# Two-layer block: shared and routed experts, linear attention, latent attention, quantised FFN

A Trainium2 kernel in Tile, and a series of changes to it. Each change is traced through the code, then its result is given.

The kernel keeps 2048 tokens in `x_res` and processes them in four blocks of 512; most matmuls use float32r high and low halves through `mm3`. A main generator (shared experts, then routed experts, then the second layer's feed-forward) is interleaved by `_emit` with side generators that normalise, route, dequantise weights and compute latent attention. `_emit` fixes only the order in which instructions are emitted: `p` sums the costs that the main generator yields, and each side has a step count and a time window. Tile dependencies then order producers and consumers across engines and DMAs, but only for a write that is emitted before its read. Tags such as `s1`, `A` and `XA` share a fixed number of slots, so the emission order also decides which tiles are alive together.

## The inputs

The reference program's inputs, by name, type and shape:

~~~text
L0_attn_x: float32 [8, 256, 256]
L0_attn_Wq: float32 [256, 256]
L0_attn_Wk: float32 [256, 256]
L0_attn_Wv: float32 [256, 256]
L0_attn_Wo: float32 [256, 256]
L0_ffn_gate_w: float32 [8, 256]
L0_ffn_shared_wg: float32 [352, 256]
L0_ffn_shared_wu: float32 [352, 256]
L0_ffn_shared_wd: float32 [256, 352]
L0_ffn_exp_wg: float32 [8, 176, 256]
L0_ffn_exp_wu: float32 [8, 176, 256]
L0_ffn_exp_wd: float32 [8, 256, 176]
L1_attn_W_d_q: float32 [85, 256]
L1_attn_b_d_q: float32 [85]
L1_attn_q_norm_g: float32 [85]
L1_attn_q_norm_b: float32 [85]
L1_attn_W_u_q: float32 [256, 85]
L1_attn_b_u_q: float32 [256]
L1_attn_W_d_kv: float32 [136, 256]
L1_attn_b_d_kv: float32 [136]
L1_attn_kv_norm_g: float32 [128]
L1_attn_kv_norm_b: float32 [128]
L1_attn_W_u_kv: float32 [384, 128]
L1_attn_b_u_kv: float32 [384]
L1_attn_W_o: float32 [256, 256]
L1_attn_b_o: float32 [256]
L1_ffn_gate_W_packed: int32 [2048, 128]
L1_ffn_gate_scales: float32 [2048, 8]
L1_ffn_up_W_packed: int32 [2048, 128]
L1_ffn_up_scales: float32 [2048, 8]
L1_ffn_down_W_packed: int32 [256, 1024]
L1_ffn_down_scales: float32 [256, 64]
~~~

## The kernel

This version passes the check below.

~~~python
from contextlib import ExitStack
import numpy as np
import concourse.bass as bass
import concourse.tile as tile
from concourse import mybir
from concourse._compat import with_exitstack
F32 = mybir.dt.float32
F32R = mybir.dt.float32r
F16 = mybir.dt.float16
BF16 = mybir.dt.bfloat16
I32 = mybir.dt.int32
U8 = mybir.dt.uint8
FP8E5 = mybir.dt.float8e5
AF = mybir.ActivationFunctionType
ALU = mybir.AluOpType
AX = mybir.AxisListType
PSUM = bass.MemoryType.PSUM
DRAM = bass.MemoryType.DRAM
NT = 16
NB = 4
NE = 8
NSLOT = 39
EPS = 1e-5
def _emit(main, sides):
    st = [[g, n, t0, t1, 0, True] for g, n, t0, t1 in sides]
    p = 0.0
    for c in main:
        p += c
        for e in st:
            while e[5] and p >= e[2] and e[4] < e[1] * min(1.0, (p - e[2]) / (e[3] - e[2])):
                e[4] += 1
                e[5] = next(e[0], None) is not None
    for e in st:
        for _ in e[0]:
            pass
def _chain(*gens):
    for g in gens:
        yield from g
S2, S1 = 18, 13
@with_exitstack
def tile_model(ctx: ExitStack, tc: tile.TileContext, a: dict, out: bass.AP):
    nc = tc.nc
    keep = ctx.enter_context(tc.tile_pool(name="keep", bufs=1))
    work = ctx.enter_context(tc.tile_pool(name="work", bufs=2))
    psum = ctx.enter_context(tc.tile_pool(name="psum", bufs=2, space=PSUM))
    dram = ctx.enter_context(tc.tile_pool(name="dram", bufs=1, space=DRAM))
    def f(ap):
        return ap.bitcast(F32)
    def s2(name, shape=(128, 512), dt=F32):
        return work.tile(list(shape), dt, name=name, tag="s2", bufs=S2)
    def s1(name, shape=(128, 256), dt=F32):
        return work.tile(list(shape), dt, name=name, tag="s1", bufs=S1)
    def s0(name, shape, dt):
        return work.tile(list(shape), dt, name=name, tag="s0", bufs=8)
    def bank(tag, shape=(128, 512)):
        return psum.tile(list(shape), F32, name="ps" + tag, tag=tag, bufs={"A": 3, "G": 3, "Y": 2}[tag])
    def load(pool, name, dtype=F32, tag=None):
        t = pool.tile(list(a[name].shape), dtype, name=name, tag=tag or name)
        nc.sync.dma_start(out=t, in_=a[name])
        return t
    def mm3(ps, lhs, rhs, start, stop):
        nc.tensor.matmul(ps, lhsT=lhs[0], rhs=rhs[0], start=start, stop=False)
        nc.tensor.matmul(ps, lhsT=lhs[0], rhs=rhs[1], start=False, stop=False)
        nc.tensor.matmul(ps, lhsT=lhs[1], rhs=rhs[0], start=False, stop=stop)
    def split(hi, lo, src, lo_eng, hi_eng=None):
        if hi_eng is nc.vector:
            nc.vector.tensor_copy(hi, src)
        else:
            nc.scalar.copy(hi, src)
        if lo_eng is nc.gpsimd:
            nc.gpsimd.tensor_tensor(lo, src, f(hi), ALU.subtract)
        else:
            nc.vector.tensor_tensor(lo, src, f(hi), ALU.subtract)
    def center(dst, src):
        st = work.tile([128, 6], F32, name="st", tag="st", bufs=4)
        nc.vector.bn_stats(st, src)
        mv = work.tile([128, 2], F32, name="mv", tag="mv", bufs=4)
        nc.vector.bn_aggr(mv, st)
        rs = work.tile([128, 2], F32, name="rs", tag="rs", bufs=4)
        nc.gpsimd.tensor_scalar(rs[:, 0:1], mv[:, 1:2], EPS, None, ALU.add)
        nc.gpsimd.tensor_tensor(rs[:, 1:2], rs[:, 0:1], neghalf, ALU.pow)
        nc.vector.tensor_scalar(dst, src, mv[:, 0:1], rs[:, 1:2], ALU.subtract, ALU.mult)
    x_res = keep.tile([128, NT, 256], F32, name="x_res")
    xv = a["x"].rearrange("(t p) h -> p t h", p=128)
    outv = out.rearrange("(t p) h -> p t h", p=128)
    for i in range(2):
        nc.sync.dma_start(out=x_res[:, 2 * i : 2 * i + 2, :], in_=xv[:, 2 * i : 2 * i + 2, :])
    ident = load(keep, "ident")
    neghalf = keep.tile([128, 1], F32, name="neghalf")
    nc.gpsimd.memset(neghalf, -0.5)
    w12 = keep.tile([128, 2, NT], F32, name="w12")
    slot = keep.tile([128, 2, NT], I32, name="slot")
    tok = keep.tile([128, NSLOT], I32, name="tok")
    eidx = keep.tile([1, NSLOT], I32, name="eidx")
    xn_d = dram.tile([2048, 256], F32, name="xn_d")
    ys_d = dram.tile([NSLOT * 128, 256], F32, name="ys_d")
    wgu_d = dram.tile([2, 2, 128, 2, 1024], F32, name="wgu_d")
    wd_d = dram.tile([8, 128, 2, 2, 256], F32, name="wd_d")
    dq_d = dram.tile([NB, 96, 16, 512], BF16, name="dq_d")
    dk_d = dram.tile([NB, 96, 16, 512], BF16, name="dk_d")
    big = ctx.enter_context(tc.tile_pool(name="big", bufs=1))
    def region(tag, shape, dt=F32R, bufs=1):
        return big.tile(list(shape), dt, name="r" + tag, tag=tag, bufs=bufs)
    def xT_tile(tag):
        return region(tag, [128, 2, 2, 512], bufs=2)
    early = ExitStack()
    rt = early.enter_context(tc.tile_pool(name="rt", bufs=1, side="right"))
    wr1 = region("R1", [128, 4352])
    gu = [wr1[:, 1408 * x : 1408 * x + 1408].rearrange("p (k m) -> p k m", k=2) for x in range(2)]
    sd = [wr1[:, 2816 + 768 * x : 2816 + 768 * x + 768].rearrange("p (c h) -> p c h", c=3) for x in range(2)]
    gw = rt.tile([128, 2, 2, 8], F32R, name="gw")
    rw_raw = s1("raw", (128, 2, 8))
    nc.sync.dma_start(out=rw_raw, in_=a["w_rt"])
    split(gw[:, :, 0, :], gw[:, :, 1, :], rw_raw, nc.vector)
    graw = {}
    for c in range(2):
        for k in range(2):
            raw = s2("raw", (128, 352))
            nc.sync.dma_start(out=raw, in_=a["w_shgu"][:, k, 352 * c : 352 * c + 352])
            graw[k, c] = raw
    def shared_gu_split(c):
        for k in range(2):
            split(gu[0][:, k, 352 * c : 352 * c + 352], gu[1][:, k, 352 * c : 352 * c + 352], graw[k, c], nc.vector if c == 0 else nc.gpsimd)
    for b in range(1, NB):
        nc.sync.dma_start(out=x_res[:, 4 * b : 4 * b + 4, :], in_=xv[:, 4 * b : 4 * b + 4, :])
    def shared_down_weights():
        for c in range(3):
            raw = s1("raw")
            nc.sync.dma_start(out=raw, in_=a["w_shd"][:, c])
            split(sd[0][:, c], sd[1][:, c], raw, nc.gpsimd)
            yield 1
    revi = load(rt, "revi")
    first0 = load(rt, "first0")
    ut = load(rt, "ut", F16)
    iot = load(rt, "iot", F16)
    jio = load(rt, "jio", F16)
    ids = load(rt, "ids")
    jrow = load(rt, "jrow")
    ones = rt.tile([128, NE], F32, name="ones")
    nc.vector.memset(ones, 1.0)
    onesh = rt.tile([128, 128], F16, name="onesh")
    nc.vector.memset(onesh, 1.0)
    lg = rt.tile([128, NT, NE], F32, name="lg")
    eg = [region(f"G{x}", [128, 5632]) for x in range(2)]
    egv = [e.rearrange("p (e k m) -> p e k m", e=NE, k=2) for e in eg]
    ed = [region(f"D{x}", [128, 4096]) for x in range(2)]
    edv = [e.rearrange("p (e k m) -> p e k m", e=NE, k=2) for e in ed]
    def routed_weights():
        for e in range(NE):
            for k in range(2):
                raw = s2("raw", (128, 352))
                nc.sync.dma_start(out=raw, in_=a["w_egu"][:, e, k])
                split(egv[0][:, e, k], egv[1][:, e, k], raw, nc.gpsimd)
                yield 0.3
            raw = s2("raw", (88, 2, 256))
            nc.sync.dma_start(out=raw, in_=a["w_ed"][:, e])
            split(edv[0][:88, e], edv[1][:88, e], raw, nc.gpsimd)
            yield 0.3
    xT = {}
    def norm_block(b, first):
        x_ = xT_tile("XA" if not first or b < 2 else "XB")
        xT[(first, b)] = (x_[:, 0], x_[:, 1])
        tps = [bank("A"), bank("A")]
        for i in range(4):
            t = 4 * b + i
            xn = s1("xn")
            center(xn, x_res[:, t, :])
            if first:
                nc.sync.dma_start(out=xn_d[128 * t : 128 * t + 128, :], in_=xn)
            for k in range(2):
                src = xn[:, 128 * k : 128 * k + 128]
                if not first:
                    src = xn.rearrange("p (h two) -> p two h", two=2)[:, k, :]
                nc.tensor.transpose(tps[k][:, 128 * i : 128 * i + 128], src, ident)
            yield 0.22
        for k in range(2):
            split(x_[:, 0, k, :], x_[:, 1, k, :], tps[k], nc.vector)
        if first:
            yield 0.0
            lp = bank("A")
            for k in range(2):
                nc.tensor.matmul(lp[:16], lhsT=gw[:, k].rearrange("p x e -> p (x e)"), rhs=x_[:, 0, k, :], start=k == 0, stop=False)
                nc.tensor.matmul(lp[:8], lhsT=gw[:, k, 0, :], rhs=x_[:, 1, k, :], start=False, stop=k == 1)
            l16 = s2("l16", (16, 512))
            nc.scalar.copy(l16, lp[:16])
            yield 0.86
            lt = bank("A", (128, 4, 2, 8))
            for i in range(4):
                nc.tensor.transpose(lt[:, i].rearrange("p x e -> p (x e)"), l16[:, 128 * i : 128 * i + 128], ident[:16, :16])
            lo8 = s1("lo8", (128, 4, 8))
            nc.vector.tensor_copy(lo8, lt[:, :, 1, :])
            nc.vector.tensor_tensor(lg[:, 4 * b : 4 * b + 4, :], lt[:, :, 0, :], lo8, ALU.add)
            yield 0.2
    def proj(ps, w, c0, m, xt):
        for k in range(2):
            mm3(ps[:m], (w[0][:, k, c0 : c0 + m], w[1][:, k, c0 : c0 + m]), (xt[0][:, k, :], xt[1][:, k, :]), k == 0, k == 1)
    hT = {}
    def shared_up(b):
        xt = xT[(True, b)]
        hT[b] = []
        for c in range(3):
            m = 96 if c == 2 else 128
            g = bank("G")
            proj(g, gu, 128 * c, m, xt)
            sg = s2("sg")
            nc.scalar.activation(sg[:m], g[:m], AF.Silu)
            yield 1.3
            u = bank("G")
            proj(u, gu, 352 + 128 * c, m, xt)
            nc.vector.tensor_tensor(sg[:m], sg[:m], u[:m], ALU.mult)
            hh, hl = s2("hh", dt=F32R), s2("hl", dt=F32R)
            split(hh[:m], hl[:m], sg[:m], nc.gpsimd)
            hT[b].append((hh, hl))
            yield 1.3
    def shared_down(b):
        for i in range(4):
            sl = slice(128 * i, 128 * i + 128)
            yp = bank("Y")
            for c in range(3):
                m = 96 if c == 2 else 128
                mm3(yp[:, :256], [h[:m, sl] for h in hT[b][c]], [w[:m, c] for w in sd], c == 0, c == 2)
            t = 4 * b + i
            nc.vector.tensor_tensor(x_res[:, t, :], x_res[:, t, :], yp[:, :256], ALU.add)
            yield 1.0
    def routing():
        shp = [128, NT, NE]
        def T(name, dt=F32, s=shp):
            return rt.tile(s, dt, name=name)
        revb = revi.unsqueeze(1).to_broadcast(shp)
        ex = T("ex")
        nc.scalar.activation(ex, lg, AF.Exp, scale=-1.0)
        nc.vector.tensor_scalar(ex, ex, 1.0, None, ALU.add)
        sc = T("sc")
        nc.vector.reciprocal(sc, ex)
        yield 0.4
        ms, ohs = [], []
        cur = sc
        for k in range(2):
            m = T(f"m{k}", s=[128, NT])
            nc.vector.tensor_reduce(m, cur, AX.X, ALU.max)
            eq = rt.tile(shp, F32, name="eq", tag="tmp", bufs=2)
            nc.vector.tensor_tensor(eq, cur, m.unsqueeze(2).to_broadcast(shp), ALU.is_equal)
            yield 0.4
            nc.vector.tensor_tensor(eq, eq, revb, ALU.mult)
            r1 = T(f"r1{k}", s=[128, NT])
            nc.vector.tensor_reduce(r1, eq, AX.X, ALU.max)
            yield 0.4
            oh = T(f"oh{k}")
            nc.vector.tensor_tensor(oh, r1.unsqueeze(2).to_broadcast(shp), revb, ALU.is_equal)
            if k == 0:
                cur = T("s2")
                nc.vector.scalar_tensor_tensor(cur, oh, -2.0, sc, ALU.mult, ALU.add)
            ms.append(m)
            ohs.append(oh)
            yield 0.4
        pick = T("pick", F16)
        nc.vector.tensor_tensor(pick, ohs[0], ohs[1], ALU.add)
        pickf = pick.rearrange("p i e -> p (i e)")
        rank = bank("A", (128, NT, NE))
        nc.tensor.matmul(rank.rearrange("p i e -> p (i e)"), lhsT=ut, rhs=pickf, start=True, stop=True)
        cntp = bank("A", (128, NT, NE))
        nc.tensor.matmul(cntp.rearrange("p i e -> p (i e)"), lhsT=onesh, rhs=pickf, start=True, stop=True)
        wsum = T("wsum", s=[128, NT])
        nc.vector.tensor_tensor(wsum, ms[0], ms[1], ALU.add)
        nc.vector.tensor_scalar(wsum, wsum, 1e-20, None, ALU.add)
        rw = T("rw", s=[128, NT])
        nc.vector.reciprocal(rw, wsum)
        for k in range(2):
            nc.vector.scalar_tensor_tensor(w12[:, k, :], ms[k], 2.5, rw, ALU.mult, ALU.mult)
        yield 0.4
        cnt = T("cnt", s=[128, NE, NT])
        nc.vector.tensor_copy(cnt, cntp.rearrange("p i e -> p e i"))
        inc = T("inc", s=[128, NE, NT])
        nc.vector.tensor_tensor_scan(
            inc.rearrange("p e i -> p (e i)"), first0, cnt.rearrange("p e i -> p (e i)"), 0.0, ALU.mult, ALU.add
        )
        yield 0.4
        exc = T("exc", s=[128, NE, NT])
        nc.vector.tensor_tensor(exc, inc, cnt, ALU.subtract)
        nti = T("nti", I32, [128, NE])
        nc.vector.tensor_scalar(nti, inc[:, :, NT - 1], 127.0, None, ALU.add)
        nc.vector.tensor_scalar(nti, nti, 7, None, ALU.logical_shift_right)
        ntf = T("ntf", s=[128, NE])
        nc.vector.tensor_copy(ntf, nti)
        yield 0.4
        cum = T("cum", s=[128, NE])
        nc.vector.tensor_tensor_scan(cum, ones, ntf, 0.0, ALU.mult, ALU.add)
        base = T("base", s=[128, NE])
        nc.vector.tensor_tensor(base, cum, ntf, ALU.subtract)
        nc.vector.scalar_tensor_tensor(
            exc, base.unsqueeze(2).to_broadcast([128, NE, NT]), 128.0, exc, ALU.mult, ALU.add
        )
        yield 0.4
        pos = T("pos")
        nc.vector.tensor_tensor(pos, rank, exc.rearrange("p e i -> p i e"), ALU.add)
        slf = T("slf", s=[128, 2, NT])
        for k in range(2):
            pk = rt.tile(shp, F32, name="pk", tag="tmp", bufs=2)
            nc.vector.tensor_tensor(pk, pos, ohs[k], ALU.mult)
            nc.vector.tensor_reduce(slf[:, k, :], pk, AX.X, ALU.add)
            yield 0.4
        nc.vector.tensor_copy(slot, slf)
        rmi = T("rmi", I32, [128, 2, NT])
        nc.vector.tensor_scalar(rmi, slot, 127, None, ALU.bitwise_and)
        sji = T("sji", I32, [128, 2, NT])
        nc.vector.tensor_scalar(sji, slot, 7, None, ALU.logical_shift_right)
        rm = T("rm", F32, [128, 2, NT])
        nc.vector.tensor_copy(rm, rmi)
        sj = T("sj", F32, [128, 2, NT])
        nc.vector.tensor_copy(sj, sji)
        yield 0.4
        le = s2("le", (1, NSLOT, NE))
        nc.vector.tensor_tensor(
            le, cum[0:1].unsqueeze(1).to_broadcast([1, NSLOT, NE]),
            jrow[0:1].unsqueeze(2).to_broadcast([1, NSLOT, NE]), ALU.is_le,
        )
        ef = rt.tile([1, NSLOT], F32, name="ef")
        nc.vector.tensor_reduce(ef, le, AX.X, ALU.add)
        nc.vector.tensor_scalar(eidx, ef, float(NE - 1), None, ALU.min)
        yield 0.4
        tokp = bank("A", (128, NSLOT))
        for k in range(2):
            for i in range(NT):
                mo = rt.tile([128, 128], F16, name="mo", tag="mo", bufs=4)
                nc.vector.tensor_scalar(mo, iot, rm[:, k, i : i + 1], None, ALU.is_equal)
                no = rt.tile([128, NSLOT], F16, name="no", tag="no", bufs=4)
                nc.vector.tensor_scalar(no, jio, sj[:, k, i : i + 1], ids[:, i : i + 1], ALU.is_equal, ALU.mult)
                nc.tensor.matmul(tokp, lhsT=mo, rhs=no, start=k == 0 and i == 0, stop=k == 1 and i == NT - 1)
                yield 0.2
        nc.vector.tensor_copy(tok, tokp)
        yield 0.1
    def dequant(pname, sname, i, dst, direct=False):
        pk = s2("pk", dt=I32)
        nc.sync.dma_start(out=pk, in_=a[pname][:, i])
        sb = s2("sb")
        nc.sync.dma_start(out=sb, in_=a[sname][:, i])
        p8 = s0("p8", (128, 512), U8)
        nc.vector.tensor_copy(p8, pk.bitcast(U8).rearrange("p (n b) -> p n b", b=4)[:, :, 0])
        p32 = p8.bitcast(I32)
        yield 0.3
        for par in range(2):
            c1 = s0("c1", (128, 128), I32)
            c2 = s0("c2", (128, 128), I32)
            if par == 0:
                nc.vector.tensor_scalar(c1, p32, 1, 0x0E0E0E0E, ALU.logical_shift_left, ALU.bitwise_and)
                nc.vector.tensor_scalar(c2, p32, 4, -0x7F7F7F80, ALU.logical_shift_left, ALU.bitwise_and)
            else:
                nc.vector.tensor_scalar(c1, p32, 3, 0x0E0E0E0E, ALU.logical_shift_right, ALU.bitwise_and)
                nc.vector.tensor_scalar(c2, p32, -0x7F7F7F80, None, ALU.bitwise_and)
            nc.vector.tensor_tensor(c1, c1, c2, ALU.bitwise_or)
            w = s2("wdq")
            nc.vector.scalar_tensor_tensor(w, c1.bitcast(FP8E5), 16384.0, sb, ALU.mult, ALU.mult)
            yield 0.5
            if direct:
                split(dst(0, par), dst(1, par), w, nc.gpsimd)
                yield 0.5
                continue
            wh, wl = s2("wh", dt=F32R), s2("wl", dt=F32R)
            split(wh, wl, w, nc.gpsimd)
            for x, t in ((0, wh), (1, wl)):
                d, tv = dst(x, par), f(t)
                if len(d.shape) == 3:
                    tv = tv.rearrange("p (c h) -> p c h", h=256)
                nc.sync.dma_start(out=d, in_=tv)
            yield 0.5
    def dequant_d(i):
        return dequant(
            "down_p", "down_s", i, lambda x, par: wd_d[2 * i : 2 * i + 2, :, x, par, :].rearrange("c p h -> p c h")
        )
    def dequant_gu(m, i):
        n = ("gate", "up")[m]
        if i < 2:
            return dequant(n + "_p", n + "_s", i, lambda x, par: wgu_d[m, x, :, par, 512 * i : 512 * i + 512])
        return dequant(
            n + "_p", n + "_s", i, lambda x, par: wgu[m][x][:, par, 512 * i : 512 * i + 512], True
        )
    def moe():
        st = {}
        def gather(j):
            xg = s1("xg")
            nc.gpsimd.indirect_dma_start(
                out=xg, out_offset=None, in_=xn_d[:, :],
                in_offset=bass.IndirectOffsetOnAxis(ap=tok[:, j : j + 1], axis=0),
            )
            st[j] = {"xg": xg}
        def xpose(j):
            tp = bank("A", (128, 256))
            for k in range(2):
                nc.tensor.transpose(tp[:, 128 * k : 128 * k + 128], st[j]["xg"][:, 128 * k : 128 * k + 128], ident)
            gh, gl = s1("gh", dt=F32R), s1("gl", dt=F32R)
            split(gh, gl, tp, nc.vector)
            st[j]["g"] = (gh, gl)
        def up(j):
            ev = nc.tensor.value_load(eidx[0:1, j : j + 1], min_val=0, max_val=NE - 1)
            st[j]["ev"] = ev
            gp = bank("G", (128, 352))
            for k in range(2):
                mm3(
                    gp, [g[:, 128 * k : 128 * k + 128] for g in st[j]["g"]],
                    [w[:, bass.ds(ev, 1), k, :] for w in egv], k == 0, k == 1,
                )
            h = s1("h", (128, 176))
            nc.scalar.activation(h, gp[:, 0:176], AF.Silu)
            nc.vector.tensor_tensor(h, h, gp[:, 176:352], ALU.mult)
            st[j]["h"] = h
        def hpose(j):
            hp = bank("A", (128, 256))
            for k in range(2):
                nc.tensor.transpose(hp[:88, 128 * k : 128 * k + 128], st[j]["h"][:, 88 * k : 88 * k + 88], ident)
            hh, hl = s1("hh", dt=F32R), s1("hl", dt=F32R)
            split(hh[:88], hl[:88], hp[:88], nc.vector)
            st[j]["hT"] = (hh, hl)
        def down(j):
            ev = st[j]["ev"]
            yp = bank("Y", (128, 256))
            for k in range(2):
                mm3(
                    yp, [h[:88, 128 * k : 128 * k + 128] for h in st[j]["hT"]],
                    [w[:88, bass.ds(ev, 1), k, :] for w in edv], k == 0, k == 1,
                )
            ys = s1("ys")
            nc.scalar.copy(ys, yp)
            nc.sync.dma_start(out=ys_d[128 * j : 128 * j + 128, :], in_=ys)
            del st[j]
        for j in range(3):
            gather(j)
        xpose(0)
        for j in range(NSLOT + 1):
            if j < NSLOT:
                up(j)
                yield 0.95
            if j + 3 < NSLOT:
                gather(j + 3)
            if j + 1 < NSLOT:
                xpose(j + 1)
            if j > 0:
                down(j - 1)
            yield 0.86
            if j < NSLOT:
                hpose(j)
            yield 0.22
    def attn_weights():
        w = region("R1", [128, 4096])
        at = [w[:, 2048 * x : 2048 * x + 2048].rearrange("p (m k e) -> p m k e", m=4, k=2) for x in range(2)]
        for m in range(4):
            raw = s2("raw", (128, 2, 256))
            nc.sync.dma_start(out=raw, in_=a["w_att"][:, m])
            split(at[0][:, m], at[1][:, m], raw, nc.gpsimd)
        return at
    def combine(t):
        for k in range(2):
            yg = s1("yg")
            nc.gpsimd.indirect_dma_start(
                out=yg, out_offset=None, in_=ys_d[:, :],
                in_offset=bass.IndirectOffsetOnAxis(ap=slot[:, k, t : t + 1], axis=0),
            )
            nc.vector.scalar_tensor_tensor(
                x_res[:, t, :], yg, w12[:, k, t : t + 1], x_res[:, t, :], ALU.mult, ALU.add
            )
    def lin_attn(at, one):
        vT = {}
        def out_proj(b):
            for i in range(4):
                sl = slice(128 * i, 128 * i + 128)
                yp = bank("Y", (128, 256))
                for ec in range(2):
                    mm3(yp, [v[:, sl] for v in vT[b][ec]], [w[:, 3, ec, :] for w in at], ec == 0, ec == 1)
                t = 4 * b + i
                nc.vector.tensor_tensor(x_res[:, t, :], x_res[:, t, :], yp, ALU.add)
                yield 0.65
        for b in range(NB):
            vT[b] = []
            for ec in range(2):
                combine(4 * b + 2 * ec)
                ps = [None] * 3
                for m in (1, 2, 0):
                    ps[m] = bank("G")
                    proj(ps[m], [w[:, m] for w in at], 128 * ec, 128, xT[(True, b)])
                    if m == 1:
                        kv = s2("kv")
                        nc.scalar.copy(kv, ps[1])
                    elif m == 2:
                        nc.vector.tensor_tensor(kv, kv, ps[2], ALU.mult)
                        cs = s2("cs")
                        for s in range(2):
                            sl = slice(256 * s, 256 * s + 256)
                            nc.vector.tensor_tensor_scan(cs[:, sl], one.to_broadcast([128, 256]), kv[:, sl], 0.0, ALU.mult, ALU.add)
                    else:
                        nc.vector.scalar_tensor_tensor(cs, cs, 0.0625, ps[0], ALU.mult, ALU.mult)
                        vh, vl = s2("vh", dt=F32R), s2("vl", dt=F32R)
                        split(vh, vl, cs, nc.gpsimd)
                        vT[b].append((vh, vl))
                    yield 1.3
                combine(4 * b + 2 * ec + 1)
                if ec == 0 and b > 0:
                    yield from out_proj(b - 1)
        yield from out_proj(NB - 1)
    for _ in norm_block(0, True):
        pass
    shared_gu_split(0)
    shared_gu_split(1)
    _emit(
        _chain(
            shared_up(0), shared_up(1), shared_down(0), shared_up(2), shared_down(1),
            shared_up(3), shared_down(2), shared_down(3),
        ),
        [
            (_chain(*[norm_block(b, True) for b in range(1, NB)]), 21, 0.5, 9.0),
            (shared_down_weights(), 3, 6.0, 12.0),
            (routing(), 49, 10.0, 36.0),
            (routed_weights(), 24, 4.0, 46.0),
        ],
    )
    early.close()
    at = attn_weights()
    one = keep.tile([128, 1], F32, name="one")
    nc.gpsimd.memset(one, 1.0)
    _emit(moe(), [(_chain(*[dequant_gu(m, i) for i in range(2) for m in range(2)], dequant_d(0)), 25, 2.0, 76.0)])
    late = ctx.enter_context(tc.tile_pool(name="late", bufs=1, side="right"))
    v_aug = late.tile([128, 4, 16, 32], F32, name="v_aug")
    nc.gpsimd.memset(v_aug, 0.0)
    nc.gpsimd.memset(v_aug[:, :, :, 16:17], 1.0)
    wgu = []
    wdc = []
    def ffn_weights():
        for m, tg in ((0, "G"), (1, "D")):
            pair = []
            for x in range(2):
                t = region(f"{tg}{x}", [128, 5632 if m == 0 else 4096])
                v = t[:, 0:4096].rearrange("p (k n) -> p k n", k=2)
                nc.sync.dma_start(out=f(v[:, :, 0:1024]), in_=wgu_d[m, x])
                pair.append(v)
                if m == 0:
                    wdc.append(t[:, 4096:5120].rearrange("p (x q h) -> p x q h", x=2, q=2))
            wgu.append(pair)
    done = [0] * NT
    def finish(t):
        done[t] += 1
        if done[t] == 2:
            nc.sync.dma_start(out=outv[:, t, :], in_=x_res[:, t, :])
    def ffn():
        pend = []
        yps = {}
        def down(b, ci, ih, il):
            w = wdc[(ci // 2) % 2]
            for i in range(4):
                sl = slice(128 * i, 128 * i + 128)
                o = yps[b][i // 2][:, i % 2, :]
                r = [w[:, x, ci % 2, :] for x in range(2)]
                nc.tensor.matmul(o, lhsT=ih[:, sl], rhs=r[0], start=ci == 0 and i % 2 == 0, stop=False)
                nc.tensor.matmul(o, lhsT=ih[:, sl], rhs=r[1], start=False, stop=False)
                nc.tensor.matmul(o, lhsT=il[:, sl], rhs=r[0], start=False, stop=ci == 15 and i % 2 == 1)
                yield 0.33
            if ci == 15:
                for i in range(4):
                    t = 4 * b + i
                    nc.vector.tensor_tensor(x_res[:, t, :], x_res[:, t, :], yps[b][i // 2][:, i % 2, :], ALU.add)
                    finish(t)
        for b in range(NB):
            xt = xT[(False, b)]
            for ci in range(16):
                if ci == 2:
                    yps[b] = [bank("Y", (128, 2, 256)) for _ in range(2)]
                if ci % 2 == 0:
                    nc.sync.dma_start(out=f(wdc[(ci // 2) % 2]), in_=wd_d[ci // 2])
                g = bank("G")
                for k in range(2):
                    cs = slice(128 * ci, 128 * ci + 128)
                    mm3(g, [w[:, k, cs] for w in wgu[0]], (xt[0][:, k, :], xt[1][:, k, :]), k == 0, k == 1)
                    yield 0.65
                gc, g2 = s2("gc"), s2("g2")
                nc.scalar.copy(gc, g)
                nc.scalar.activation(g2, g, AF.Square)
                nc.vector.scalar_tensor_tensor(g2, g2, 1.0 / 0.044715, gc, ALU.add, ALU.mult)
                nc.scalar.activation(g2, g2, AF.Tanh, scale=0.7978845608028654 * 0.044715)
                u = bank("G")
                for k in range(2):
                    mm3(u, [w[:, k, cs] for w in wgu[1]], (xt[0][:, k, :], xt[1][:, k, :]), k == 0, k == 1)
                    yield 0.65
                nc.vector.scalar_tensor_tensor(g2, g2, 1.0, gc, ALU.add, ALU.mult)
                nc.vector.scalar_tensor_tensor(gc, g2, 0.5, u, ALU.mult, ALU.mult)
                ih, il = s2("ih", dt=F32R), s2("il", dt=F32R)
                split(ih, il, gc, nc.gpsimd)
                pend.append((b, ci, ih, il))
                if len(pend) > 2:
                    yield from down(*pend.pop(0))
        for p in pend:
            yield from down(*p)
    lw = {}
    def attn1_weights():
        w = region("R1", [128, 3328])
        wdn = [w[:, 512 * x : 512 * x + 512].rearrange("p (k m) -> p k m", k=2) for x in range(2)]
        wuk = [w[:, 1024 + 384 * x : 1024 + 384 * x + 384] for x in range(2)]
        wo1 = [w[:, 1792 + 512 * x : 1792 + 512 * x + 512].rearrange("p (k m) -> p k m", k=2) for x in range(2)]
        wq = w[:85, 2816:3328].rearrange("p (x c m) -> p x c m", x=2, c=2)
        for name, ws in (("w_dn", wdn), ("w_ukv", wuk), ("w_o1", wo1)):
            sh = list(a[name].shape)
            raw = s2("raw", [sh[0], sh[1] * sh[2]])
            rv = raw.rearrange("p (k m) -> p k m", k=sh[1]) if sh[1] > 1 else raw
            nc.sync.dma_start(out=rv, in_=a[name] if sh[1] > 1 else a[name][:, 0])
            split(ws[0], ws[1], rv, nc.gpsimd)
        for n in ("bdn", "bvo", "lnp", "bqk", "csb", "cmask"):
            lw[n] = load(late, n)
        uq, csw = s2("uq", (85, 3, 128)), s2("csw", (85, 3, 128))
        nc.sync.dma_start(out=uq, in_=a["w_uq"])
        nc.sync.dma_start(out=csw, in_=a["csw"])
        nc.vector.tensor_tensor(uq, uq, csw, ALU.mult)
        nc.vector.tensor_tensor(uq[:, 1, :], uq[:, 1, :], uq[:, 2, :], ALU.add)
        split(wq[:, 0], wq[:, 1], uq[:, 0:2, :], nc.gpsimd)
        bq4 = late.tile([128, 2], F32, name="bq4")
        bqk, csb = lw["bqk"], lw["csb"]
        nc.vector.tensor_scalar(bq4[:, 0:1], bqk[:, 0:1], 0.25, None, ALU.mult)
        nc.vector.tensor_scalar(bq4[:, 1:2], bqk[:, 1:2], csb[:, 0:1], None, ALU.mult)
        nc.vector.scalar_tensor_tensor(bq4[:, 1:2], bqk[:, 2:3], csb[:, 1:2], bq4[:, 1:2], ALU.mult, ALU.add)
        lw.update(wdn=wdn, wuk=wuk, wo1=wo1, wuq=[wq[:, x] for x in range(2)], bq4=bq4)
        lw["aug"] = []
        for i in range(2):
            ag = region("XB", [128, 2, 8, 256], BF16, bufs=2)
            nc.vector.memset(ag[96:98, 1], 1.0)
            lw["aug"].append(ag)
    def split3(src, p):
        pcs = [s1(f"pc{i}", (128, 512), BF16) for i in range(3)]
        r = s2("r3")
        nc.vector.tensor_copy(pcs[0][:p], src)
        nc.vector.tensor_tensor(r[:p], src, pcs[0][:p], ALU.subtract)
        nc.scalar.copy(pcs[1][:p], r[:p])
        nc.gpsimd.tensor_tensor(pcs[2][:p], r[:p], pcs[1][:p], ALU.subtract)
        return pcs
    QS = ((0, 1, 2), (3, 4), (5,))
    KS = ((0, 3, 5), (1, 4), (2,))
    kvl = {}
    def latents(b):
        xt = xT[(False, b)]
        wdn, wuk, wuq = lw["wdn"], lw["wuk"], lw["wuq"]
        tq, tk = None, None
        cns = []
        def tr(i):
            sl = slice(128 * i, 128 * i + 128)
            nc.tensor.transpose(tq[:104, sl], cns[i][:, 0:104], ident)
            nc.tensor.transpose(tk[:, sl], cns[i][:, 128:256], ident)
        tq, tk = bank("A"), bank("A")
        for i in range(4):
            ps = bank("A", (128, 256))
            sl = slice(128 * i, 128 * i + 128)
            for k in range(2):
                mm3(ps, [x[:, k, sl] for x in xt], [w[:, k, :] for w in wdn], k == 0, k == 1)
            c = s1("c")
            nc.vector.tensor_tensor(c, ps, lw["bdn"], ALU.add)
            cn = s1("cn")
            nc.gpsimd.memset(cn[:, 85:96], 0.0)
            center(cn[:, 0:85], c[:, 0:85])
            center(cn[:, 128:256], c[:, 96:224])
            nc.vector.tensor_copy(cn[:, 96:104], c[:, 224:232])
            cns.append(cn)
            yield 0.65
            if i > 0:
                tr(i - 1)
                yield 0.22
        yield 0.0
        tr(3)
        krT = s2("krT", (8, 512))
        nc.vector.tensor_copy(krT, tq[96:104, :])
        lat = []
        lnp = lw["lnp"]
        for j, (p, src) in enumerate(((85, tq), (128, tk))):
            cl = s2("cl")
            nc.scalar.activation(cl[:p], src[:p], AF.Identity, scale=lnp[:p, 2 * j : 2 * j + 1], bias=lnp[:p, 2 * j + 1 : 2 * j + 2])
            ch, c2 = s2("ch", dt=F32R), s2("c2", dt=F32R)
            split(ch[:p], c2[:p], cl[:p], nc.vector)
            lat.append((ch[:p], c2[:p]))
        yield 0.22
        def send(dst, pcs, slots, half, bc):
            for pc, ss in zip(pcs, slots):
                for s0 in ss:
                    d = dst[b, 16 * s0 + half : 16 * s0 + half + 8]
                    if bc:
                        nc.sync.dma_start(out=d, in_=pc[:8].unsqueeze(1).to_broadcast([8, 16, 512]))
                    else:
                        nc.sync.dma_start(out=d.rearrange("d h t -> (d h) t"), in_=pc)
        send(dk_d, split3(krT, 8), KS, 8, True)
        for w, l, bias, dst, sl, half in (
            ([w[:, 0, :] for w in wuq], lat[0], lw["bq4"][:, 0:1], dq_d, QS, 0),
            ([w[:, 1, :] for w in wuq], lat[0], lw["bq4"][:, 1:2], dq_d, QS, 8),
            ([w[:, 0:128] for w in wuk], lat[1], lw["bqk"][:, 3:4], dk_d, KS, 0),
        ):
            ps = bank("A")
            mm3(ps, w, l, True, True)
            qa = s2("qa")
            nc.scalar.activation(qa, ps, AF.Identity, bias=bias)
            send(dst, split3(qa, 128), sl, half, False)
            yield 0.65
        kvl[b] = lat[1]
    def values(q):
        b = q // 2
        for i in range(2):
            ps = bank("A", (128, 256))
            o = 256 * (q % 2) + 128 * i
            mm3(ps, [x[:, o : o + 128] for x in kvl[b]], [w[:, 128:384] for w in lw["wuk"]], True, True)
            nc.vector.tensor_tensor(
                v_aug[:, 2 * (q % 2) + i, :, 0:16], ps.rearrange("p (h d) -> p h d", d=16),
                lw["bvo"][:, 0].rearrange("p (h d) -> p h d", d=16), ALU.add,
            )
            yield 1
    yT = {}
    def scores_max(n):
        b, s, hf = n // 4, n // 2 % 2, n % 2
        cmask = lw["cmask"]
        qg, kg = lw["aug"][n % 2][:, 0], lw["aug"][n % 2][:, 1]
        hs = slice(8 * hf, 8 * hf + 8)
        ts = slice(256 * s, 256 * s + 256)
        nc.sync.dma_start(out=qg[0:96], in_=dq_d[b, :, hs, ts])
        nc.sync.dma_start(out=kg[0:96], in_=dk_d[b, :, hs, ts])
        mq = work.tile([128, 2, 8], F32, name="mq", tag="mq", bufs=2)
        for _ in range(3):
            yield 1
        for qt in (1, 0):
            nk = 256 if qt else 128
            per = 512 // nk
            for h0 in range(0, 8, per):
                ps = bank("A")
                for h in range(h0, h0 + per):
                    nc.tensor.matmul(
                        ps[:, (h - h0) * nk : (h - h0 + 1) * nk],
                        lhsT=qg[0:96, h, 128 * qt : 128 * qt + 128], rhs=kg[0:96, h, 0:nk], start=True, stop=True,
                    )
                for h in range(h0, h0 + per):
                    junk = s0("junk", (128, 256), BF16)
                    nc.vector.tensor_tensor_reduce(
                        junk[:, :nk], ps[:, (h - h0) * nk : (h - h0 + 1) * nk], cmask[:, 256 - nk :],
                        1.0, -1e30, ALU.add, ALU.max, mq[:, qt, h : h + 1],
                    )
                yield 1
        yield 1
        mt = bank("A", (128, 256))
        for qt in range(2):
            nc.tensor.transpose(mt[:8, 128 * qt : 128 * qt + 128], mq[:, qt, :], ident)
        nmh, nml = s0("nmh", (8, 256), BF16), s0("nml", (8, 256), BF16)
        nc.scalar.activation(nmh, mt[:8], AF.Copy, scale=-1.0)
        nc.vector.scalar_tensor_tensor(nml, mt[:8], -1.0, nmh, ALU.mult, ALU.subtract)
        nc.sync.dma_start(out=qg[96:97], in_=nmh)
        nc.sync.dma_start(out=qg[97:98], in_=nml)
        yield 1
    def probs_values(n):
        b, s, hf = n // 4, n // 2 % 2, n % 2
        qg, kg = lw["aug"][n % 2][:, 0], lw["aug"][n % 2][:, 1]
        ysb = {}
        def keep_causal(p, m):
            nc.gpsimd.affine_select(p, p, [[0, m], [1, 128]], ALU.is_ge, 0.0, base=0, channel_multiplier=-1)
        def pv(g, pts, p1):
            o = bank("A", (128, 256))
            for x in range(4):
                h = 8 * hf + 4 * g + x
                nc.tensor.matmul(o[32 * x : 32 * x + 32, :], lhsT=v_aug[:, 2 * s, h, :], rhs=pts[x // 2][:, x % 2, :], start=True, stop=False)
            for x in range(4):
                h = 8 * hf + 4 * g + x
                nc.tensor.matmul(o[32 * x : 32 * x + 32, 128:256], lhsT=v_aug[:, 2 * s + 1, h, :], rhs=p1[:, x, :], start=False, stop=True)
            ysb[g] = s1("ysb")
            nc.scalar.copy(ysb[g], o)
        pend = None
        for g in range(2):
            pts = []
            for hp in range(2):
                ps = bank("A")
                for x in range(2):
                    h = 4 * g + 2 * hp + x
                    nc.tensor.matmul(ps[:, 256 * x : 256 * x + 256], lhsT=kg[0:98, h, 0:128], rhs=qg[0:98, h, :], start=True, stop=True)
                pt = s2("pt", (128, 2, 256))
                nc.scalar.activation(pt.rearrange("p x q -> p (x q)"), ps, AF.Exp)
                keep_causal(pt[:, :, 0:128], 2)
                pts.append(pt)
                yield 1
            ps = bank("A")
            for x in range(4):
                h = 4 * g + x
                nc.tensor.matmul(ps[:, 128 * x : 128 * x + 128], lhsT=kg[0:98, h, 128:256], rhs=qg[0:98, h, 128:256], start=True, stop=True)
            p1 = s2("p1", (128, 4, 128))
            nc.scalar.activation(p1.rearrange("p x q -> p (x q)"), ps, AF.Exp)
            keep_causal(p1, 4)
            yield 1
            if pend:
                pv(*pend)
                yield 1
            pend = (g, pts, p1)
        yield 1
        pv(*pend)
        yield 1
        yns = []
        for qt in range(2):
            yt = bank("A", (128, 256))
            for g in range(2):
                nc.tensor.transpose(yt[:, 128 * g : 128 * g + 128], ysb[g][:, 128 * qt : 128 * qt + 128], ident)
            ytv = yt.rearrange("p (h c) -> p h c", c=32)
            rz = work.tile([128, 8], F32, name="rz", tag="rz", bufs=2)
            nc.vector.reciprocal(rz, ytv[:, :, 16])
            yn = s0("yn", (128, 128), F32)
            nc.vector.tensor_tensor(
                yn.rearrange("p (h d) -> p h d", d=16), ytv[:, :, 0:16],
                rz.unsqueeze(2).to_broadcast([128, 8, 16]), ALU.mult,
            )
            yns.append(yn)
            yield 1
        tp = bank("A", (128, 256))
        for qt in range(2):
            nc.tensor.transpose(tp[:, 128 * qt : 128 * qt + 128], yns[qt], ident)
        yh, yl = s1("yh", dt=F32R), s1("yl", dt=F32R)
        split(yh, yl, tp, nc.vector)
        yT[n] = (yh, yl)
        yield 1
        if hf == 1:
            yield 1
            for qt in range(2):
                po = bank("A", (128, 256))
                sl = slice(128 * qt, 128 * qt + 128)
                for k in range(2):
                    mm3(po, [y[:, sl] for y in yT[n - 1 + k]], [w[:, k, :] for w in lw["wo1"]], k == 0, k == 1)
                t = 4 * b + 2 * s + qt
                nc.vector.tensor_tensor(x_res[:, t, :], x_res[:, t, :], po, ALU.add)
                nc.gpsimd.tensor_tensor(x_res[:, t, :], x_res[:, t, :], lw["bvo"][:, 1], ALU.add)
                finish(t)
                yield 1
    for _ in lin_attn(at, one):
        pass
    ffn_weights()
    for _ in norm_block(0, False):
        pass
    attn1_weights()
    CH = 3.92
    sides = []
    def side(g, n, t0, t1):
        sides.append((t0, (g, n, CH * t0, CH * t1)))
    side(latents(0), 14, 0.2, 4.0)
    for n in range(16):
        o = 3.4 * n
        side(scores_max(n), 12, 4.5 + o, 7.4 + o)
        side(probs_values(n), 15 if n % 2 else 12, 8.2 + o, 11.2 + o)
    for q in range(8):
        side(values(q), 2, 6.8 * q + 1.4 + 3.0, 6.8 * q + 7.0)
    for b in range(1, NB):
        side(norm_block(b, False), 5, 13.6 * b - 6.0, 13.6 * b - 2.0)
        side(latents(b), 14, 13.6 * b - 2.0, 13.6 * b + 3.6)
    side(dequant_d(1), 5, 0.2, 2.5)
    side(_chain(dequant_gu(0, 2), dequant_gu(1, 2)), 10, 2.5, 7.0)
    side(dequant_d(2), 5, 5.0, 7.0)
    side(_chain(dequant_gu(0, 3), dequant_gu(1, 3)), 10, 7.0, 11.0)
    side(dequant_d(3), 5, 9.0, 11.0)
    _emit(ffn(), [s for _, s in sorted(sides, key=lambda z: z[0])])
def layout(i):
    f4 = np.float32
    o = {}
    g = {k: np.asarray(v) for k, v in i.items()}
    o["x"] = g["L0_attn_x"].reshape(2048, 256)
    def kp(wt):
        return wt.reshape(2, 128, -1).transpose(1, 0, 2)
    o["w_shgu"] = kp(np.concatenate([g["L0_ffn_shared_wg"].T, g["L0_ffn_shared_wu"].T], 1))
    o["w_rt"] = kp(g["L0_ffn_gate_w"].T)
    sd = np.zeros((384, 256), f4)
    sd[:352] = g["L0_ffn_shared_wd"].T
    o["w_shd"] = sd.reshape(3, 128, 256).transpose(1, 0, 2)
    o["w_att"] = np.stack([kp(g["L0_attn_" + n].T) for n in ("Wq", "Wk", "Wv", "Wo")], 1)
    egu = np.concatenate([g["L0_ffn_exp_wg"], g["L0_ffn_exp_wu"]], 1)
    o["w_egu"] = egu.transpose(2, 0, 1).reshape(2, 128, 8, 352).transpose(1, 2, 0, 3)
    o["w_ed"] = g["L0_ffn_exp_wd"].transpose(2, 0, 1).reshape(2, 88, 8, 256).transpose(1, 2, 0, 3)
    o["ident"] = np.eye(128, dtype=f4)
    o["revi"] = np.broadcast_to(8 - np.arange(8, dtype=f4), (128, 8))
    fi = np.ones((128, 8, 16), f4)
    fi[:, :, 0] = 0
    o["first0"] = fi.reshape(128, 128)
    o["ut"] = np.triu(np.ones((128, 128)), 1).astype(np.float16)
    o["iot"] = np.broadcast_to(np.arange(128), (128, 128)).astype(np.float16)
    o["jio"] = np.broadcast_to(np.arange(NSLOT), (128, NSLOT)).astype(np.float16)
    o["ids"] = (np.arange(16)[None, :] * 128 + np.arange(128)[:, None]).astype(f4)
    o["jrow"] = np.arange(NSLOT, dtype=f4)[None, :]
    def kr(wt):
        return wt.reshape(128, 2, -1)
    wq, wkv = g["L1_attn_W_d_q"].T, g["L1_attn_W_d_kv"].T
    z = np.zeros
    o["w_dn"] = kr(np.concatenate([wq, z((256, 11), f4), wkv, z((256, 24), f4)], 1))
    bd = np.concatenate([g["L1_attn_b_d_q"], z(11, f4), g["L1_attn_b_d_kv"], z(24, f4)])
    o["bdn"] = np.broadcast_to(bd, (128, 256))
    uq = g["L1_attn_W_u_q"].reshape(16, 16, 85)
    bq = g["L1_attn_b_u_q"].reshape(16, 16)
    sw = (np.arange(8) + 4) % 8 + 8
    sel = [np.arange(8), np.arange(8, 16), sw]
    o["w_uq"] = np.stack([uq[:, d].transpose(2, 1, 0).reshape(85, 128) for d in sel], 1)
    ukv = g["L1_attn_W_u_kv"].reshape(16, 24, 128)
    bkv = g["L1_attn_b_u_kv"].reshape(16, 24)
    o["w_ukv"] = np.concatenate(
        [ukv[:, :8].transpose(2, 1, 0).reshape(128, 128), ukv[:, 8:].reshape(256, 128).T], 1
    )[:, None, :]
    o["w_o1"] = kp(g["L1_attn_W_o"].T)
    o["bqk"] = np.stack([bq[:, d].T.reshape(128) for d in sel] + [bkv[:, :8].T.reshape(128)], 1)
    o["bvo"] = np.broadcast_to(np.stack([bkv[:, 8:].reshape(256), g["L1_attn_b_o"]]), (128, 2, 256))
    lnp = z((128, 4), f4)
    lnp[:85, 0] = g["L1_attn_q_norm_g"]
    lnp[:85, 1] = g["L1_attn_q_norm_b"]
    lnp[:, 2] = g["L1_attn_kv_norm_g"]
    lnp[:, 3] = g["L1_attn_kv_norm_b"]
    o["lnp"] = lnp
    inv = (f4(1.0) / f4(10000.0)) ** (np.arange(0, 8, 2, dtype=f4) / f4(8))
    fr = np.arange(16, dtype=f4)[:, None] * inv[None, :]
    cos, sin = np.cos(fr).astype(f4) * f4(0.25), np.sin(fr).astype(f4) * f4(0.25)
    c8 = np.concatenate([cos, cos], 1).T.reshape(128)
    s8 = np.concatenate([sin, -sin], 1).T.reshape(128)
    o["csb"] = np.stack([c8, s8], 1)
    o["csw"] = np.broadcast_to(np.stack([np.full(128, 0.25, f4), c8, s8]), (85, 3, 128))
    m = z((128, 256), f4)
    m[:, 128:] = np.where(np.arange(128)[None, :] > np.arange(128)[:, None], f4(-1e30), f4(0))
    o["cmask"] = m
    for n in ("gate", "up"):
        p = g[f"L1_ffn_{n}_W_packed"].reshape(8, 128, 2, 128)
        o[n + "_p"] = p.transpose(3, 0, 2, 1).reshape(128, 4, 512)
        sc = g[f"L1_ffn_{n}_scales"].reshape(8, 128, 2, 8)
        o[n + "_s"] = np.repeat(sc.transpose(3, 0, 2, 1).reshape(8, 4, 512), 16, 0)
    o["down_p"] = g["L1_ffn_down_W_packed"].T.reshape(8, 128, 256).transpose(1, 0, 2).reshape(128, 4, 512)
    o["down_s"] = np.repeat(
        g["L1_ffn_down_scales"].T.reshape(8, 8, 256).transpose(1, 0, 2).reshape(8, 4, 512), 16, 0
    )
    return {k: np.ascontiguousarray(v) for k, v in o.items()}
def kernel(**inputs):
    import concourse.bacc as _bacc
    import concourse.tile as _tile
    from concourse.bass_utils import run_bass_kernel_spmd as _run
    nc = _bacc.Bacc("TRN2", target_bir_lowering=False, num_devices=1)
    lay = layout(inputs)
    arrays, aps = {}, {}
    for name, arr in lay.items():
        arrays[f"in_{name}"] = arr
        aps[name] = nc.dram_tensor(f"in_{name}", arr.shape, mybir.dt.from_np(arr.dtype), kind="ExternalInput").ap()
    out = nc.dram_tensor("out_0", (2048, 256), F32, kind="ExternalOutput").ap()
    with _tile.TileContext(nc) as tc:
        tile_model(tc, aps, out)
    r = _run(nc, [arrays], core_ids=[0])
    return r.results[0]["out_0"].reshape(8, 256, 256)
~~~

## The check

Each version is built for the chip and then run in the instruction-level simulator with its race detector on. The run must end, and the outputs must be finite and agree with the reference within bounds. A version can fail by a data race (a PSUM bank conflict among them), a semaphore race, a deadlock, NaN or inf, wrong values, a read of memory that it has not written, or a refusal by the build. The simulator fills memory that was never written with NaN and refuses most reads of bytes that still belong to an earlier tile. Tile gives a tile its slot at its first write; tiles of one tag take their slots in the order in which the code first writes them, while other ready work may be reordered; a deadlock over slots is found when the kernel is built.

## Change 1, to the kernel above

~~~diff
--- before.py
+++ after.py
@@ -21,15 +21,23 @@
 NE = 8
 NSLOT = 39
 EPS = 1e-5
+LAG = 1.0
 def _emit(main, sides):
     st = [[g, n, t0, t1, 0, True] for g, n, t0, t1 in sides]
     p = 0.0
+    def due(e):
+        return e[2] + (e[3] - e[2]) * (e[4] + 0.5) / e[1]
     for c in main:
         p += c
-        for e in st:
-            while e[5] and p >= e[2] and e[4] < e[1] * min(1.0, (p - e[2]) / (e[3] - e[2])):
-                e[4] += 1
-                e[5] = next(e[0], None) is not None
+        lag = 0.0
+        while True:
+            ready = [e for e in st if e[5] and due(e) <= p - lag]
+            if not ready:
+                break
+            e = min(ready, key=due)
+            e[4] += 1
+            e[5] = next(e[0], None) is not None
+            lag = LAG
     for e in st:
         for _ in e[0]:
             pass
@@ -505,7 +513,7 @@
             shared_up(3), shared_down(2), shared_down(3),
         ),
         [
-            (_chain(*[norm_block(b, True) for b in range(1, NB)]), 21, 0.5, 9.0),
+            (_chain(*[norm_block(b, True) for b in range(1, NB)]), 28, 0.5, 9.0),
             (shared_down_weights(), 3, 6.0, 12.0),
             (routing(), 49, 10.0, 36.0),
             (routed_weights(), 24, 4.0, 46.0),
@@ -632,13 +640,7 @@
     def latents(b):
         xt = xT[(False, b)]
         wdn, wuk, wuq = lw["wdn"], lw["wuk"], lw["wuq"]
-        tq, tk = None, None
         cns = []
-        def tr(i):
-            sl = slice(128 * i, 128 * i + 128)
-            nc.tensor.transpose(tq[:104, sl], cns[i][:, 0:104], ident)
-            nc.tensor.transpose(tk[:, sl], cns[i][:, 128:256], ident)
-        tq, tk = bank("A"), bank("A")
         for i in range(4):
             ps = bank("A", (128, 256))
             sl = slice(128 * i, 128 * i + 128)
@@ -652,12 +654,16 @@
             center(cn[:, 128:256], c[:, 96:224])
             nc.vector.tensor_copy(cn[:, 96:104], c[:, 224:232])
             cns.append(cn)
-            yield 0.65
-            if i > 0:
-                tr(i - 1)
-                yield 0.22
+            yield 0.0
         yield 0.0
-        tr(3)
+        tq = bank("A")
+        for i in range(4):
+            nc.tensor.transpose(tq[:104, 128 * i : 128 * i + 128], cns[i][:, 0:104], ident)
+        yield 0.44
+        tk = bank("A")
+        for i in range(4):
+            nc.tensor.transpose(tk[:, 128 * i : 128 * i + 128], cns[i][:, 128:256], ident)
+        yield 0.44
         krT = s2("krT", (8, 512))
         nc.vector.tensor_copy(krT, tq[96:104, :])
         lat = []
~~~

The change makes `_emit` run the earliest-due side step, with further steps only when overdue by `LAG`, paces the first `norm_block` chain by 28, and moves the `tq` and `tk` transposes in `latents` after its tile loop. Two things are to be checked: whether `latents(b)` emits every write to `dq_d` and `dk_d` before `scores_max` reads them, and whether the four held `cn` tiles fit the `s1` slots.

After the edit `latents` yields eleven times, and its last `send` is emitted on the eleventh step. `min(ready, key=due)` takes the smallest due among all live sides, and one threshold `p - lag` applies to all of them, so side steps are emitted in due order. In units of `CH`, `latents(0)` owes the eleventh step at 0.2 + 3.8 × 10.5/14 = 3.05, and `scores_max(0)` its first at 4.62. For b ≥ 1 the figures are 13.6b + 2.2 and 13.6b + 4.62. Each write to `dq_d` and `dk_d` therefore precedes its reads, and the tile dependency orders the DMAs.

Each `cn` lives from its own step to the seventh, which fills `tk`. Four are held, beside one `c` read within its step. `probs_values` holds at most two `ysb` and four `yh`/`yl` tiles meanwhile. `norm_block(b, False)` owes its last step at 13.6b - 2.4, before `latents(b)` opens at 13.6b - 1.8, so no `xn` is open; the `split3` pieces come after the transposes. That is 4 + 1 + 2 + 4 = 11 of 13 `s1` slots, and the held tiles fit.

Verdict: it passes the check.

Result: the version passed the check.

## Change 2, to the kernel above

~~~diff
--- before.py
+++ after.py
@@ -828,7 +828,7 @@
     sides = []
     def side(g, n, t0, t1):
         sides.append((t0, (g, n, CH * t0, CH * t1)))
-    side(latents(0), 14, 0.2, 4.0)
+    side(latents(0), 16, 0.2, 4.0)
     for n in range(16):
         o = 3.4 * n
         side(scores_max(n), 12, 4.5 + o, 7.4 + o)
@@ -836,8 +836,8 @@
     for q in range(8):
         side(values(q), 2, 6.8 * q + 1.4 + 3.0, 6.8 * q + 7.0)
     for b in range(1, NB):
-        side(norm_block(b, False), 5, 13.6 * b - 6.0, 13.6 * b - 2.0)
-        side(latents(b), 14, 13.6 * b - 2.0, 13.6 * b + 3.6)
+        side(norm_block(b, False), 7, 13.6 * b - 6.0, 13.6 * b - 2.0)
+        side(latents(b), 16, 13.6 * b - 2.0, 13.6 * b + 3.6)
     side(dequant_d(1), 5, 0.2, 2.5)
     side(_chain(dequant_gu(0, 2), dequant_gu(1, 2)), 10, 2.5, 7.0)
     side(dequant_d(2), 5, 5.0, 7.0)
~~~

The change raises the step counts by which `_emit` paces `latents` from 14 to 16 and the second-layer `norm_block` from 5 to 7, leaving their time windows alone. Two things are to be checked: whether `tps`, `tq`, `tk` and the other tiles of tag `A` never need more than three banks at once, and whether each `XA` slot's last `ffn` read is emitted before `norm_block(b, False)` rewrites it.

Tag `A` has three banks; with three for `G` and two for `Y` they make the eight that the Trainium skill's page "PSUM — Partial Sum Buffer" gives. In the last `_emit` only `norm_block` (`tps`) and `latents` (`tq`, `tk`) keep `A` tiles across a yield, two each. `scores_max`, `probs_values` and `values` fill and read each `A` tile within one step. In units of `CH`, `norm_block(b, False)` holds `tps` from 13.6b - 6.0 to its fifth step, at 13.6b - 6.0 + 4 × 4/7 = 13.6b - 3.71. `latents(b)` opens at 13.6b - 2.0, and `latents(b - 1)` closes before 13.6b - 10.0. The pairs never overlap, so two held banks plus one passing bank make three.

The fifth step also writes the `XA` tile. For b = 2 that is `p` = 92.06, and block 0's last `xt` read is emitted by 16 × 2.6 + 13 × 1.32 = 58.76. For b = 3 it is 145.38 against 121.48 for block 1. For b = 1 the slot's last earlier readers are in `lin_attn`, which is exhausted before this `_emit`. Each rewrite follows its slot's last read.

Verdict: it passes the check.

Result: the version passed the check.

## Change 3, on top of change 1

~~~diff
--- before.py
+++ after.py
@@ -168,19 +168,25 @@
     def norm_block(b, first):
         x_ = xT_tile("XA" if not first or b < 2 else "XB")
         xT[(first, b)] = (x_[:, 0], x_[:, 1])
-        tps = [bank("A"), bank("A")]
+        xns = []
         for i in range(4):
             t = 4 * b + i
             xn = s1("xn")
             center(xn, x_res[:, t, :])
             if first:
                 nc.sync.dma_start(out=xn_d[128 * t : 128 * t + 128, :], in_=xn)
-            for k in range(2):
-                src = xn[:, 128 * k : 128 * k + 128]
+            xns.append(xn)
+            yield 0.0
+        yield 0.0
+        tps = []
+        for k in range(2):
+            tps.append(bank("A"))
+            for i in range(4):
+                src = xns[i][:, 128 * k : 128 * k + 128]
                 if not first:
-                    src = xn.rearrange("p (h two) -> p two h", two=2)[:, k, :]
+                    src = xns[i].rearrange("p (h two) -> p two h", two=2)[:, k, :]
                 nc.tensor.transpose(tps[k][:, 128 * i : 128 * i + 128], src, ident)
-            yield 0.22
+        yield 0.88
         for k in range(2):
             split(x_[:, 0, k, :], x_[:, 1, k, :], tps[k], nc.vector)
         if first:
@@ -513,7 +519,7 @@
             shared_up(3), shared_down(2), shared_down(3),
         ),
         [
-            (_chain(*[norm_block(b, True) for b in range(1, NB)]), 28, 0.5, 9.0),
+            (_chain(*[norm_block(b, True) for b in range(1, NB)]), 21, 0.5, 9.0),
             (shared_down_weights(), 3, 6.0, 12.0),
             (routing(), 49, 10.0, 36.0),
             (routed_weights(), 24, 4.0, 46.0),
@@ -648,6 +654,7 @@
                 mm3(ps, [x[:, k, sl] for x in xt], [w[:, k, :] for w in wdn], k == 0, k == 1)
             c = s1("c")
             nc.vector.tensor_tensor(c, ps, lw["bdn"], ALU.add)
+            yield 0.65
             cn = s1("cn")
             nc.gpsimd.memset(cn[:, 85:96], 0.0)
             center(cn[:, 0:85], c[:, 0:85])
~~~

The change has `norm_block` normalise four tiles before transposing them, with more yields, returns the first chain's count to 21, and adds a yield in `latents`. Two things are to be checked: whether all of `lg` is written before `routing` reads it in its `Exp`, and whether `norm_block(b, False)` emits its split into `xT[(False, b)]` before `latents(b)` reads that tile.

`norm_block(b, True)` now yields nine times: five 0.0, then 0.88, 0.0, 0.86 and 0.2. Three blocks make 27 steps, and the add into `lg[:, 12:16, :]` runs on the 27th. With a count of 21 over 0.5 to 9.0, that step is due at 0.5 + 8.5 × 26.5/21 = 11.23. `routing` owes its first step at 10 + 26 × 0.5/49 = 10.27, and that step holds `nc.scalar.activation(ex, lg, AF.Exp, scale=-1.0)` over all of `lg`. `min(ready, key=due)` emits side steps in due order, so only 24 chain steps (the 24th due at 10.01) stand before the `Exp`. Blocks 0 to 2 of `lg` are written; tiles 12 to 15 are not, and no dependency makes the `Exp` wait.

`norm_block(b, False)` now needs seven steps at a count of 5, so its split is due at 13.6b - 6.0 + 4 × 6.5/5 = 13.6b - 0.8, in units of `CH`. `latents(b)` reads that tile at 13.6b - 1.8, which is a second fault. It needs `wdn`, whose single `R1` slot frees only after `lin_attn`, so the `Exp` over a partly written `lg` is met first.

Verdict: it reads memory that it has not written, or goes out of bounds.

Result: the version read memory that it had not written, or went out of bounds.

~~~text
RuntimeError: Attempt to read data for sbuf tensor lg_124 (id: 29) accessed memory that's partially uninitialized
~~~

## Change 4, to the kernel above

~~~diff
--- before.py
+++ after.py
@@ -24,12 +24,18 @@
 def _emit(main, sides):
     st = [[g, n, t0, t1, 0, True] for g, n, t0, t1 in sides]
     p = 0.0
+    def due(e):
+        return e[2] + (e[3] - e[2]) * (e[4] + 0.5) / e[1]
     for c in main:
         p += c
-        for e in st:
-            while e[5] and p >= e[2] and e[4] < e[1] * min(1.0, (p - e[2]) / (e[3] - e[2])):
-                e[4] += 1
-                e[5] = next(e[0], None) is not None
+        ready = [e for e in st if e[5] and due(e) <= p]
+        for _ in range(1 + len(ready) // 3):
+            if not ready:
+                break
+            e = min(ready, key=due)
+            e[4] += 1
+            e[5] = next(e[0], None) is not None
+            ready = [e for e in ready if e[5] and due(e) <= p]
     for e in st:
         for _ in e[0]:
             pass
~~~

The change makes `_emit` run side steps in order of due time and caps how many run after each main step by the number of ready generators. Two things are to be checked: whether `shared_down_weights` has written all three chunks of `sd` before `shared_down(0)` reads them, and whether the `dequant_d` and `dequant_gu` steps write `wd_d` and `wgu` before `ffn` reads those parts.

`shared_down(0)` starts after twelve main steps, `p` = 1.3 to 15.6, and its first tile reads `w[:m, c]` of `sd` for c = 0, 1, 2. The loop `range(1 + len(ready) // 3)` allows one side step while at most two sides are ready, and two when three or four are. Up to `p` = 6.5 only the norm chain and `routed_weights` are due: five steps. From 7.8 to 15.6 three or four are due: seven main steps, fourteen side steps. The nineteen earliest dues are sixteen norm steps (up to 6.77), two of `routed_weights` (4.88 and 6.63) and one of `shared_down_weights` (7.0). That one writes chunk 0; chunks 1 and 2, due at 9.0 and 11.0, are still unemitted. The matmuls for c = 1 read part of `wr1` that nothing has written.

`dequant_d(1)` owes its last step at 3.92 × 2.27 = 8.90. Eight `latents(0)` steps share that range, thirteen in all, and 24 main steps pass before `ci` 4 loads `wd_d[2]`, so that part is written. All `ffn` reads lie in the last `_emit`; `shared_down(0)` in the first is reached before any of them.

Verdict: it reads memory that it has not written, or goes out of bounds.

Result: the version read memory that it had not written, or went out of bounds.

~~~text
RuntimeError: Attempt to read data for sbuf tensor rR1_89 (id: 13) accessed memory that's uninitialized
~~~

## Change 5, on top of change 1

~~~diff
--- before.py
+++ after.py
@@ -168,19 +168,25 @@
     def norm_block(b, first):
         x_ = xT_tile("XA" if not first or b < 2 else "XB")
         xT[(first, b)] = (x_[:, 0], x_[:, 1])
-        tps = [bank("A"), bank("A")]
+        xns = []
         for i in range(4):
             t = 4 * b + i
             xn = s1("xn")
             center(xn, x_res[:, t, :])
             if first:
                 nc.sync.dma_start(out=xn_d[128 * t : 128 * t + 128, :], in_=xn)
-            for k in range(2):
-                src = xn[:, 128 * k : 128 * k + 128]
+            xns.append(xn)
+            yield 0.0
+        yield 0.0
+        tps = []
+        for k in range(2):
+            tps.append(bank("A"))
+            for i in range(4):
+                src = xns[i][:, 128 * k : 128 * k + 128]
                 if not first:
-                    src = xn.rearrange("p (h two) -> p two h", two=2)[:, k, :]
+                    src = xns[i].rearrange("p (h two) -> p two h", two=2)[:, k, :]
                 nc.tensor.transpose(tps[k][:, 128 * i : 128 * i + 128], src, ident)
-            yield 0.22
+        yield 0.88
         for k in range(2):
             split(x_[:, 0, k, :], x_[:, 1, k, :], tps[k], nc.vector)
         if first:
@@ -648,6 +654,7 @@
                 mm3(ps, [x[:, k, sl] for x in xt], [w[:, k, :] for w in wdn], k == 0, k == 1)
             c = s1("c")
             nc.vector.tensor_tensor(c, ps, lw["bdn"], ALU.add)
+            yield 0.65
             cn = s1("cn")
             nc.gpsimd.memset(cn[:, 85:96], 0.0)
             center(cn[:, 0:85], c[:, 0:85])
~~~

The change has `norm_block` normalise four tiles before transposing them bank by bank, with more yields, and adds a yield in `latents` before each `cn` is made; the pacing counts stay. Two things are to be checked: whether the last `norm_block(b, True)` writes its part of `lg` before `routing` reads it, and whether the split into `xT[(False, b)]` is emitted before `latents(b)` reads it.

A `norm_block(b, True)` now yields nine times, so the three blocks take 27 steps, the last of which adds into `lg[:, 12:16, :]`. The version it starts from paces this chain by 28 over 0.5 to 9.0, which makes that step due at 0.5 + 8.5 × 26.5/28 = 8.54. `routing` owes its first step, the `Exp` over `lg`, at 10.27. `min(ready, key=due)` emits side steps in due order, so all of `lg` is written first and this place holds.

`norm_block(b, False)` now yields six times, and its split into `xT[(False, b)]` runs on the seventh step. At a count of 5, in units of `CH`, the seventh is due at 13.6b - 6.0 + 4 × 6.5/5 = 13.6b - 0.8. `latents(b)` owes its first step at 13.6b - 2.0 + 5.6 × 0.5/14 = 13.6b - 1.8, and that step's `mm3` already reads `xt`. For b = 1 the read is emitted at 11.8; the transposes follow at 12.0 and the split at 12.8. The key exists since the block's first step, but its tile has no write yet. Its bytes still belong to a first-layer `XA` tile, so `latents(1)` would project that tile's data.

Verdict: it reads memory that it has not written, or goes out of bounds.

Result: the version read memory that it had not written, or went out of bounds.

~~~text
RuntimeError: Attempt to read data for sbuf tensor rXA_4587 (id: 876) accessed memory that's potentially conflicting with
  - rXA_216 (line 111, id: 54)
~~~
